# Moving the expert-weight preparation into the first trip, with new staging memory, and deepening the hidden-layer pipeline of the trip that has no attention

A Trainium2 kernel in raw Bass, reviewed for correctness before it was run.

## The reference

~~~python
import numpy as np
import jax
import jax.numpy as jnp
def _softmax(x, axis=-1):
    return jax.nn.softmax(x, axis=axis)
def _gelu(x):
    return jax.nn.gelu(x, approximate=True)
def _silu(x):
    return jax.nn.silu(x)
def _sigmoid(x):
    return jax.nn.sigmoid(x)
def _layernorm(x, axis=-1, eps=1e-05):
    m = jnp.mean(x, axis=axis, keepdims=True)
    v = jnp.var(x, axis=axis, keepdims=True)
    return (x - m) / jnp.sqrt(v + eps)
def _scatter_add(tgt, idx, src, axis=0):
    return tgt.at[idx].add(src)
def _segment_sum(src, seg, n):
    return jax.ops.segment_sum(src, seg, n)
kernel_name = 'mk_seq_postln_d1_jaxref_r8_4de9b0'
def setup_inputs(seed: int=0):
    np.random.seed(seed)
    _w = jnp.asarray
    def _L0_attn_setup():
        import jax, jax.numpy as jnp
        import numpy as np
        B, N, DIM = (4, 128, 128)
        HEADS, DH = (16, 64)
        INNER = HEADS * DH
        PROJ_H = max(16, DH // 8)
        TOP_K = 32
        TEMP = 1.0
        SCALE = DH ** (-0.5)
        LN_EPS = 1e-05
        def _soma_gate(token_feat, ln_g, ln_b, w1, b1, w2, b2):
            mu = token_feat.mean(axis=-1, keepdims=True)
            var = token_feat.var(axis=-1, keepdims=True)
            H = (token_feat - mu) * jax.lax.rsqrt(var + LN_EPS) * ln_g + ln_b
            h = jax.nn.gelu(H @ w1.T + b1, approximate=False)
            scores = (h @ w2.T + b2)[..., 0]
            scores = scores / (TEMP + 1e-12)
            topk_vals, topk_idx = jax.lax.top_k(scores, TOP_K)
            b_idx = jnp.arange(scores.shape[0])[:, None]
            scores = jnp.full_like(scores, -1000000000.0).at[b_idx, topk_idx].set(topk_vals)
            return jax.nn.sigmoid(scores)
        key = jax.random.key(seed)
        ks = jax.random.split(key, 9)
        s = 0.02
        return {'x': jax.random.normal(ks[0], (B, N, DIM), dtype=jnp.float32), 'w_qkv': jax.random.normal(ks[1], (3 * INNER, DIM), dtype=jnp.float32) * s, 'w_out': jax.random.normal(ks[2], (DIM, INNER), dtype=jnp.float32) * s, 'b_out': jnp.zeros((DIM,), dtype=jnp.float32), 'ln_g': jnp.ones((DH,), dtype=jnp.float32), 'ln_b': jnp.zeros((DH,), dtype=jnp.float32), 'w1': jax.random.normal(ks[3], (PROJ_H, DH), dtype=jnp.float32) * s, 'b1': jnp.zeros((PROJ_H,), dtype=jnp.float32), 'w2': jax.random.normal(ks[4], (1, PROJ_H), dtype=jnp.float32) * s, 'b2': jnp.zeros((1,), dtype=jnp.float32)}
    _L0_attn_in = _L0_attn_setup()
    def _L0_ffn_setup():
        import jax, jax.numpy as jnp
        import numpy as np
        EMB = 128
        HEADS = 16
        SEQ = 256
        LATENT = 64
        N_EXP = 8
        TOP_K = 2
        EXP_DIM = 256
        BATCH = 2
        EPS = 1e-06
        def _rmsnorm(x, g):
            return x * jax.lax.rsqrt(jnp.mean(x * x, axis=-1, keepdims=True) + EPS) * g
        def _mla(h, Wq, Wdkv, Wuk, Wuv, Wo):
            B, S, D = h.shape
            hd = D // HEADS
            q = (h @ Wq).reshape(B, S, HEADS, hd)
            c = h @ Wdkv
            k = (c @ Wuk).reshape(B, S, HEADS, hd)
            v = (c @ Wuv).reshape(B, S, HEADS, hd)
            scores = jnp.einsum('bqhd,bkhd->bhqk', q, k) / jnp.sqrt(jnp.asarray(hd, h.dtype))
            causal = jnp.tril(jnp.ones((S, S), bool))
            scores = jnp.where(causal, scores, jnp.asarray(-1000000000.0, h.dtype))
            a = jax.nn.softmax(scores, axis=-1)
            out = jnp.einsum('bhqk,bkhd->bqhd', a, v).reshape(B, S, D)
            return out @ Wo
        def _moe(h, gate_w, w1, w2):
            B, S, D = h.shape
            t = h.reshape(B * S, D)
            logits = t @ gate_w
            top_v, top_i = jax.lax.top_k(logits, TOP_K)
            gates = jax.nn.softmax(top_v, axis=-1)
            T = t.shape[0]
            combine = jnp.zeros((T, N_EXP), t.dtype).at[jnp.arange(T)[:, None], top_i].add(gates)
            hid = jax.nn.silu(jnp.einsum('td,edh->teh', t, w1))
            ye = jnp.einsum('teh,ehd->ted', hid, w2)
            out = jnp.einsum('te,ted->td', combine, ye)
            return out.reshape(B, S, D)
        key = jax.random.key(seed)
        ks = jax.random.split(key, 12)
        s = 0.02
        return {'x': jax.random.normal(ks[0], (BATCH, SEQ, EMB), jnp.float32), 'g1': jnp.ones((EMB,), jnp.float32), 'Wq': jax.random.normal(ks[1], (EMB, EMB), jnp.float32) * s, 'Wdkv': jax.random.normal(ks[2], (EMB, LATENT), jnp.float32) * s, 'Wuk': jax.random.normal(ks[3], (LATENT, EMB), jnp.float32) * s, 'Wuv': jax.random.normal(ks[4], (LATENT, EMB), jnp.float32) * s, 'Wo': jax.random.normal(ks[5], (EMB, EMB), jnp.float32) * s, 'g2': jnp.ones((EMB,), jnp.float32), 'gate_w': jax.random.normal(ks[6], (EMB, N_EXP), jnp.float32) * s, 'w1': jax.random.normal(ks[7], (N_EXP, EMB, EXP_DIM), jnp.float32) * s, 'w2': jax.random.normal(ks[8], (N_EXP, EXP_DIM, EMB), jnp.float32) * s}
    _L0_ffn_in = _L0_ffn_setup()
    _d = {'L0_attn_x': _L0_attn_in['x'], 'L0_attn_w_qkv': _L0_attn_in['w_qkv'], 'L0_attn_w_out': _L0_attn_in['w_out'], 'L0_attn_b_out': _L0_attn_in['b_out'], 'L0_attn_ln_g': _L0_attn_in['ln_g'], 'L0_attn_ln_b': _L0_attn_in['ln_b'], 'L0_attn_w1': _L0_attn_in['w1'], 'L0_attn_b1': _L0_attn_in['b1'], 'L0_attn_w2': _L0_attn_in['w2'], 'L0_attn_b2': _L0_attn_in['b2'], 'L0_ffn_g1': _L0_ffn_in['g1'], 'L0_ffn_Wq': _L0_ffn_in['Wq'], 'L0_ffn_Wdkv': _L0_ffn_in['Wdkv'], 'L0_ffn_Wuk': _L0_ffn_in['Wuk'], 'L0_ffn_Wuv': _L0_ffn_in['Wuv'], 'L0_ffn_Wo': _L0_ffn_in['Wo'], 'L0_ffn_g2': _L0_ffn_in['g2'], 'L0_ffn_gate_w': _L0_ffn_in['gate_w'], 'L0_ffn_w1': _L0_ffn_in['w1'], 'L0_ffn_w2': _L0_ffn_in['w2']}
    _x0 = _d['L0_attn_x']
    _d['L0_attn_x'] = jax.random.normal(jax.random.fold_in(jax.random.key(seed), 1), (8, 512, 128), dtype=_x0.dtype)
    del _x0
    return _d
def reference(L0_attn_x, L0_attn_w_qkv, L0_attn_w_out, L0_attn_b_out, L0_attn_ln_g, L0_attn_ln_b, L0_attn_w1, L0_attn_b1, L0_attn_w2, L0_attn_b2, L0_ffn_g1, L0_ffn_Wq, L0_ffn_Wdkv, L0_ffn_Wuk, L0_ffn_Wuv, L0_ffn_Wo, L0_ffn_g2, L0_ffn_gate_w, L0_ffn_w1, L0_ffn_w2):
    def _L0_attn_ref(x, w_qkv, w_out, b_out, ln_g, ln_b, w1, b1, w2, b2):
        import jax, jax.numpy as jnp
        import numpy as np
        B, N, DIM = (4, 128, 128)
        HEADS, DH = (16, 64)
        INNER = HEADS * DH
        PROJ_H = max(16, DH // 8)
        TOP_K = 32
        TEMP = 1.0
        SCALE = DH ** (-0.5)
        LN_EPS = 1e-05
        def _soma_gate(token_feat, ln_g, ln_b, w1, b1, w2, b2):
            mu = token_feat.mean(axis=-1, keepdims=True)
            var = token_feat.var(axis=-1, keepdims=True)
            H = (token_feat - mu) * jax.lax.rsqrt(var + LN_EPS) * ln_g + ln_b
            h = jax.nn.gelu(H @ w1.T + b1, approximate=False)
            scores = (h @ w2.T + b2)[..., 0]
            scores = scores / (TEMP + 1e-12)
            topk_vals, topk_idx = jax.lax.top_k(scores, TOP_K)
            b_idx = jnp.arange(scores.shape[0])[:, None]
            scores = jnp.full_like(scores, -1000000000.0).at[b_idx, topk_idx].set(topk_vals)
            return jax.nn.sigmoid(scores)
        Bx, Nx, _ = x.shape
        qkv = x @ w_qkv.T
        q, k, v = jnp.split(qkv, 3, axis=-1)
        to_heads = lambda t: t.reshape(Bx, Nx, HEADS, DH).transpose(0, 2, 1, 3)
        q, k, v = (to_heads(q), to_heads(k), to_heads(v))
        dots = jnp.einsum('bhid,bhjd->bhij', q, k) * SCALE
        q_mean = q.mean(axis=1)
        gate = _soma_gate(q_mean, ln_g, ln_b, w1, b1, w2, b2)
        dots = dots * (gate[:, None, :, None] * gate[:, None, None, :])
        attn = jax.nn.softmax(dots, axis=-1)
        out = jnp.einsum('bhij,bhjd->bhid', attn, v)
        out = out.transpose(0, 2, 1, 3).reshape(Bx, Nx, INNER)
        return out @ w_out.T + b_out
    def _L0_ffn_ref(x, g1, Wq, Wdkv, Wuk, Wuv, Wo, g2, gate_w, w1, w2):
        import jax, jax.numpy as jnp
        import numpy as np
        EMB = 128
        HEADS = 16
        SEQ = 256
        LATENT = 64
        N_EXP = 8
        TOP_K = 2
        EXP_DIM = 256
        BATCH = 2
        EPS = 1e-06
        def _rmsnorm(x, g):
            return x * jax.lax.rsqrt(jnp.mean(x * x, axis=-1, keepdims=True) + EPS) * g
        def _mla(h, Wq, Wdkv, Wuk, Wuv, Wo):
            B, S, D = h.shape
            hd = D // HEADS
            q = (h @ Wq).reshape(B, S, HEADS, hd)
            c = h @ Wdkv
            k = (c @ Wuk).reshape(B, S, HEADS, hd)
            v = (c @ Wuv).reshape(B, S, HEADS, hd)
            scores = jnp.einsum('bqhd,bkhd->bhqk', q, k) / jnp.sqrt(jnp.asarray(hd, h.dtype))
            causal = jnp.tril(jnp.ones((S, S), bool))
            scores = jnp.where(causal, scores, jnp.asarray(-1000000000.0, h.dtype))
            a = jax.nn.softmax(scores, axis=-1)
            out = jnp.einsum('bhqk,bkhd->bqhd', a, v).reshape(B, S, D)
            return out @ Wo
        def _moe(h, gate_w, w1, w2):
            B, S, D = h.shape
            t = h.reshape(B * S, D)
            logits = t @ gate_w
            top_v, top_i = jax.lax.top_k(logits, TOP_K)
            gates = jax.nn.softmax(top_v, axis=-1)
            T = t.shape[0]
            combine = jnp.zeros((T, N_EXP), t.dtype).at[jnp.arange(T)[:, None], top_i].add(gates)
            hid = jax.nn.silu(jnp.einsum('td,edh->teh', t, w1))
            ye = jnp.einsum('teh,ehd->ted', hid, w2)
            out = jnp.einsum('te,ted->td', combine, ye)
            return out.reshape(B, S, D)
        x = x + _mla(_rmsnorm(x, g1), Wq, Wdkv, Wuk, Wuv, Wo)
        x = x + _moe(_rmsnorm(x, g2), gate_w, w1, w2)
        return x
    x = L0_attn_x
    x = _layernorm(x + _L0_attn_ref(x, L0_attn_w_qkv, L0_attn_w_out, L0_attn_b_out, L0_attn_ln_g, L0_attn_ln_b, L0_attn_w1, L0_attn_b1, L0_attn_w2, L0_attn_b2), axis=-1)
    x = _layernorm(x + _L0_ffn_ref(x, L0_ffn_g1, L0_ffn_Wq, L0_ffn_Wdkv, L0_ffn_Wuk, L0_ffn_Wuv, L0_ffn_Wo, L0_ffn_g2, L0_ffn_gate_w, L0_ffn_w1, L0_ffn_w2), axis=-1)
    return x
_drawn_inputs = setup_inputs
def setup_inputs(seed=0):
    import zlib
    import numpy as np
    out = dict(_drawn_inputs(seed))
    spreads = {'L0_attn_b_out': (0.0, 0.1),
     'L0_attn_ln_g': (1.0, 0.6),
     'L0_attn_ln_b': (0.0, 0.8),
     'L0_attn_b1': (0.0, 0.8),
     'L0_ffn_g1': (1.0, 0.6),
     'L0_ffn_g2': (1.0, 0.6)}
    factors = {'L0_attn_w_qkv': 8.0,
     'L0_attn_w_out': 8.0,
     'L0_attn_w1': 8.0,
     'L0_attn_w2': 8.0,
     'L0_ffn_Wq': 8.0,
     'L0_ffn_Wdkv': 8.0,
     'L0_ffn_Wuk': 8.0,
     'L0_ffn_Wuv': 8.0,
     'L0_ffn_Wo': 8.0,
     'L0_ffn_gate_w': 4.802,
     'L0_ffn_w1': 4.219,
     'L0_ffn_w2': 4.203}
    for name, (base, spread) in spreads.items():
        noise = np.random.default_rng([zlib.crc32(name.encode()), seed]).standard_normal(out[name].shape)
        drawn = base * np.exp(spread * noise) if base else spread * noise
        out[name] = jnp.asarray(drawn.astype(out[name].dtype))
    for name, factor in factors.items():
        out[name] = (out[name] * factor).astype(out[name].dtype)
    return out
~~~

## The kernel before

This version passed the check below.

Parts that the change does not touch are left out, as marked.

~~~python
from contextlib import ExitStack
import numpy as np
import concourse.bass as bass
from concourse import mybir
ALU = mybir.AluOpType
ACT = mybir.ActivationFunctionType
AX = mybir.AxisListType.X
F32 = mybir.dt.float32
F32R = mybir.dt.float32r
BF16 = mybir.dt.bfloat16
NEG_MAX = float(np.finfo(np.float32).min)
ds = bass.ds
B, T, D = 8, 512, 128
P = 128
C = T // P
NC = B * C
H, DH = 16, 64
INNER = H * DH
NI = INNER // P
TOPK = 32
HB = P // TOPK
NH = B // HB
GH = 16
GR0 = 32
LN_EPS = 1e-5
RMS_EPS = 1e-6
MH, MD = 16, 8
LAT = 64
NG = MH // 4
R = 32
SHIFT = 3 * MD
NE, EH = 8, 256
BIG = -1e30
# ... lines 34 to 42 left out
def gated_attention(nc, keep, x, xT, wqkvT, woutT, b_out, ln_g, ln_b, w1gT, b1g, w2gT, b2g):
    X, ident, mhalf, r1 = keep["X"], keep["ident"], keep["mhalf"], keep["r1"]
    ctx = ExitStack()
    with ctx:
        def sb(name, shape, dt=F32):
            return ctx.enter_context(nc.sbuf_tensor(name, shape, dt))
        def sem(name):
            return ctx.enter_context(nc.semaphore(name))
        XT = sb("XT", [P, B * T])
        WQKV = sb("WQKV", [P, 3 * INNER])
        WOUT = sb("WOUT", [P, NI, D])
# ... lines 54 to 86 left out
        GR = sb("GR", [P, NC, 2 * TOPK + 1])
        SR = sb("SR", [P, NH, T])
# ... lines 89 to 91 left out
        QK = sb("QK", [P, 2 * NI, B * TOPK])
        V = sb("V", [P, NH, INNER])
        S0 = sb("S0", [P, NH, H, TOPK])
        mx = sb("mx", [P, NH, 6, H])
        BD = sb("BD", [P, H, P])
        BDT = sb("BDT", [P, H, P])
        OT = sb("OT", [P, NI, P])
# ... lines 99 to 109 left out
        bank = [ctx.enter_context(nc.psum_tensor(f"a{i}", [P, 512], F32)) for i in range(8)]
# ... lines 111 to 132 left out
        def _(sp):
# ... lines 134 to 140 left out
            for k in range(2):
                sp.dma_start(w1raw[DH * k:DH * k + DH, GR0 * k:GR0 * k + GH], w1gT).then_inc(ld_zero, 16)
                sp.dma_start(b1col[GR0 * k:GR0 * k + GH, :], b1g).then_inc(ld_zero, 16)
                sp.dma_start(w2col[GR0 * k:GR0 * k + GH, :], w2gT).then_inc(ld_zero, 16)
# ... lines 145 to 213 left out
        def _(pe):
            mm = nc.tensor.matmul
            pe.wait_ge(ld_gate, 16 * 5)
            pe.wait_ge(ld_zero, 16 * 6)
            mm(bank[7][0:64, 0:1], w1raw[:, :], bcol[:, :], start=True, stop=True).then_inc(cb_ps, 1)
            pe.wait_ge(wc_ready, 1)
            pe.wait_ge(consts, 1)
# ... lines 221 to 230 left out
            for j in range(B // 2):
# ... lines 232 to 237 left out
                if j >= 2:
                    pe.wait_ge(g_used, j - 1)
                mm(bank[6 + j % 2][0:64, :], ones64[:, :], sq[:, j % 2, :], start=True, stop=True).then_inc(g_ps, 1)
            for j in range(B // 2):
                pe.wait_ge(gelu, j + 1)
# ... lines 243 to 273 left out
            for n in range(NH):
                for k in range(2):
                    if n == 1:
                        pe.wait_ge(v_sb, k + 1)
                    mm(bank[6 + k][:, :], Xc[:, P * n:P * n + P],
                       WQKV[:, 2 * INNER + 512 * k:2 * INNER + 512 * k + 512], start=True, stop=True).then_inc(v_ps, 1)
            for i in range(NI):
                last = mm(bank[4][:, B * i:B * i + B], WQKV[:, 2 * INNER + P * i:2 * INNER + P * i + P], xm[:, :],
# ... lines 282 to 284 left out
            for i in range(NI):
                mm(bank[5][0:B, 0:D], vmT[:, i, :], WOUT[:, i, :], start=(i == 0), stop=False)
            mm(bank[5][0:B, 0:D], ones8[:, :], bout[:, :], start=False, stop=True).then_inc(base_ps, 1)
            pe.wait_ge(base_sb, 1)
            for b in range(B):
# ... lines 290 to 335 left out
        def _(act):
            A = nc.scalar.activation
# ... lines 338 to 347 left out
            for j in range(B // 2):
                act.wait_ge(hpre, j + 1)
                A(hid[:, j, :], hid[:, j, :], ACT.Gelu, bias=cbias[:, :]).then_inc(gelu, 1)
            act.wait_ge(sc_sb, 1)
            A(gv[:, :], scores[:, :], ACT.Sigmoid).then_inc(sig, 1)
# ... lines 353 to 389 left out
        def _(dve):
            V_ = nc.vector
# ... lines 392 to 407 left out
            for j in range(B // 2):
                dve.wait_ge(g_ps, j + 1)
                V_.tensor_scalar(var[:, j, :], bank[6 + j % 2][0:64, :], LN_EPS, None, ALU.add).then_inc(g_used, 1)
            for j in range(B // 2):
                dve.wait_ge(std_ready, j + 1)
                own(V_.reciprocal(var[:, j, :], var[:, j, :]))
                V_.tensor_tensor(hid[:, j, :], bank[2 + j][0:64, :], var[:, j, :], ALU.mult).then_inc(hpre, 1)
            dve.wait_ge(sc_ps, 1)
            ins = V_.tensor_scalar(scores[:, :], bank[0][0:B, :], b2col[:, :], None, ALU.add)
# ... lines 417 to 425 left out
            own(V_.tensor_tensor(pos[:, :], pos[:, :], mask[:, :], ALU.mult))
            V_.tensor_scalar(slot[:, :], pos[:, :], -1.0, None, ALU.add).then_inc(slot_ready, 1)
            dve.wait_ge(slotT_ps, 1)
            V_.tensor_copy(slotT[:, :, :], bank[1][:, 0:B * C].rearrange("p (c b) -> p b c", b=B))
# ... lines 430 to 451 left out
            for i in range(NI // 2):
                dve.wait_ge(qk_ps, i + 1)
                V_.tensor_scalar(QK[:, 2 * i:2 * i + 2, :], bank[i % 4][:, :].rearrange("p (k t) -> p k t", k=2),
                                 DH ** -0.5, None, ALU.mult).then_inc(q_sb, 1)
            dve.wait_ge(vm_ps, 1)
            V_.tensor_copy(vmT[:, :, :], bank[4][:, 0:NI * B].rearrange("p (i b) -> p i b", b=B)).then_inc(vm_sb, 1)
# ... lines 458 to 464 left out
            for n in range(NH):
# ... lines 466 to 473 left out
                own(V_.tensor_reduce(m, S0[:, n, :, :], AX, ALU.max))
                V_.tensor_scalar(m, m, 0.0, None, ALU.max).then_inc(s_shift, 1)
                dve.wait_ge(s_shift, 2 * n + 1)
                V_.tensor_tensor(S0[:, n, :, :], S0[:, n, :, :], m.unsqueeze(2).broadcast_to([P, H, TOPK]),
                                 ALU.subtract).then_inc(s_shift, 1)
                dve.wait_ge(em, n + 1)
                dve.wait_ge(s_exp, n + 1)
# ... lines 481 to 495 left out
            def offset(b):
                dve.wait_ge(rstd_ready, b + 1)
                cs = slice(C * b, C * b + C)
                V_.scalar_tensor_tensor(out=off[:, cs], in0=mv[:, cs, 0], scalar=-1.0, in1=rs[:, cs],
                                        op0=ALU.mult, op1=ALU.mult).then_inc(off_ready, 1)
                own(V_.tensor_tensor(sqr[:, cs], rs[:, cs], rs[:, cs], ALU.mult))
                own(V_.tensor_tensor(sqr[:, cs], sqr[:, cs], mv[:, cs, 1], ALU.mult))
                V_.tensor_scalar(ve[:, cs], sqr[:, cs], RMS_EPS, None, ALU.add).then_inc(ms_ready, 1)
            for b in range(B):
                dve.wait_ge(at_ps, b + 1)
# ... lines 506 to 514 left out
                own(last)
                V_.tensor_scalar(ve[:, C * b:C * b + C], mv[:, C * b:C * b + C, 1], LN_EPS, None,
                                 ALU.add).then_inc(ve_ready, 1)
                if b:
                    offset(b - 1)
            offset(B - 1)
            dve.wait_ge(r1_ready, B)
SCORE_STEPS, WEIGHT_STEPS = 12, 12
SCORES = ([(c, h, 2) for c in (0, 1) for h in (0, 2)] + [(c, h, 1) for c in (2, 3) for h in range(4)])
WEIGHTS = ([(c, h, 1) for c in (0, 1) for h in range(4)] + [(c, h, 2) for c in (2, 3) for h in (0, 2)])
WEIGHED = [4, 8, 10, 12]
ADD_LAG = 4
UNIT_SLOTS = [18, 19, 20, 22, 23, 25, 26, 27, 29, 30, 31, 33, 34, 35, 37, 38, 39, 41, 42, 44, 45, 46]
SPARE = ("turn", "attnT", "project", "tokensT", "logits", "shiftT", "keys", "queries", "nextT", "qkv")
def order_of_trip():
    steps = []
    at = {
        0: [("here", "shift", 1)],
        1: [("here", "keys", 3)],
        2: [("here", "queries", 3), ("here", "place", 3)],
        3: [("here", "shiftT", 1), ("end", "add", NE - 1)],
        4: [("rest", "turn", 0), ("end", "norm", 0)],
        5: [("rest", "turn", 1)],
        6: [("ahead", "next", 0), ("rest", "turn", 2)],
        7: [("rest", "turn", 3), ("end", "norm root", 0)],
        8: [("ahead", "nextT", 0)],
        9: [("rest", "attnT", 0), ("end", "result", 0)],
        10: [("ahead", "qkv", 0), ("ahead", "parts", 0)],
        11: [("rest", "project", 0), ("rest", "statistics", 0)],
        12: [("rest", "moments", 0), ("ahead", "qkv", 1), ("here", "shift", 2),
             ("ahead", "parts", 1)],
        13: [("rest", "root", 0), ("ahead", "qkv", 2), ("ahead", "parts", 2)],
        14: [("rest", "scale", 0), ("rest", "residuals", 0)],
        15: [("here", "shiftT", 2)],
        16: [("rest", "tokensT", 0), ("rest", "split", 0)],
        17: [("ahead", "qkv", 3), ("ahead", "parts", 3)],
        18: [("rest", "logits", 0), ("rest", "rank", 0), ("ahead", "values", 0)],
        19: [("ahead", "keys", 4), ("rest", "compare", 0)],
        20: [("ahead", "queries", 4), ("ahead", "place", 4), ("rest", "count", 0)],
        21: [("rest", "combine", 0)],
        24: [("here", "shift", 3)],
        25: [("ahead", "keys", 5)],
        26: [("ahead", "queries", 5), ("ahead", "place", 5)],
        27: [("here", "shiftT", 3)],
        30: [("ahead", "values", 1)],
        36: [("ahead", "shift", 4)],
        37: [("ahead", "keys", 6)],
        38: [("ahead", "queries", 6), ("ahead", "place", 6)],
        39: [("ahead", "shiftT", 4)],
        42: [("ahead", "values", 2)],
    }
    units = [("hidden", 0)]
    for e in range(NE):
        units += [("hidden", k) for k in (2 * e + 1, 2 * e + 2) if k < 2 * NE - 1]
        units += [("hidden", 2 * NE - 1)] * (e == NE - 2) + [("down", e)]
    lagging = []
    def unit():
        if units:
            what = units.pop(0)
            steps.append(("rest",) + what)
            lagging.append([what, 0])
        for item in list(lagging):
            item[1] += 1
            if item[1] == 2:
                steps.append(("rest", {"hidden": "gate", "down": "sum"}[item[0][0]], item[0][1]))
                if item[0][0] == "hidden":
                    lagging.remove(item)
            elif item[1] == ADD_LAG:
                if item[0][1] < NE - 1:
                    steps.append(("rest", "add", item[0][1]))
                lagging.remove(item)
    for slot in range(NG * WEIGHT_STEPS):
        n = slot + 2 * SCORE_STEPS
        steps.append(("here", "weight", slot))
        part = "here" if n < NG * SCORE_STEPS else "ahead"
        steps.append((part, "score", n))
        if slot % SCORE_STEPS == 0 and slot:
            before = "here" if n - 1 < NG * SCORE_STEPS else "ahead"
            steps.append((before, "maximum", n - 1))
        elif slot % SCORE_STEPS:
            steps.append((part, "maximum", n - 1))
        g, k = divmod(slot, WEIGHT_STEPS)
        for c in range(C):
            if (k - 1) % WEIGHT_STEPS == WEIGHED[c] % WEIGHT_STEPS and slot > 1:
                done = C * g + c - (C if k == 1 else 0)
                steps.append(("here", "value", done))
# ... lines 601 to 611 left out
def causal_attention_and_experts(nc, keep, g2, gate_w, w1, w2, out):
# ... lines 613 to 616 left out
    with ctx:
        def sb(name, shape, dt=F32):
            return ctx.enter_context(nc.sbuf_tensor(name, shape, dt))
        def sem(name):
            return ctx.enter_context(nc.semaphore(name))
# ... lines 622 to 634 left out
        shift = sb("shift", [P, C, 4, 2], F32R)
        shiftT = sb("shiftT", [4 * 2, 2, T], F32R)
        prob = sb("prob", [P, 2, 4, T])
        oT = sb("oT", [P, NG, T])
        rden = sb("rden", [P, C, MH])
        attn = sb("attn", [P, C, D])
        attnT = sb("attnT", [P, T])
        x2 = sb("x2", [P, C, D])
        prod = sb("prod", [P, 2, C, D])
# ... lines 644 to 646 left out
        st3, mv3, ve3, rs3 = sb("st3", [P, C, 6]), sb("mv3", [P, C, 2]), sb("ve3", [P, C]), sb("rs3", [P, C])
        lg, lgx, ex = sb("lg", [P, C, NE]), sb("lgx", [P, C, NE]), sb("ex", [P, C, NE])
        before, equal = sb("before", [P, C, NE, NE]), sb("equal", [P, C, NE, NE])
        rank, top1 = sb("rank", [P, C, NE]), sb("top1", [P, C])
        wsum, wrec = sb("wsum2", [P, C]), sb("wrec", [P, C])
        comb = sb("comb", [P, C, NE])
        hid = sb("hid2", [P, 2, 2, T])
        tanh = sb("tanh", [P, 2, T])
        vstage = sb("vstage", [P, C, D])
        tTh, tTl = sb("tTh", [P, T], F32R), sb("tTl", [P, T], F32R)
        acc = sb("acc", [P, C, D])
        outb = sb("outb", [P, C, D])
        w1raw = prob[:, 0, :, :].rearrange("p a t -> p (a t)").rearrange("p (e h) -> p e h", e=NE)
        psS = ctx.enter_context(nc.psum_tensor("psS", [P, 2, 512], F32))
        psW = ctx.enter_context(nc.psum_tensor("psW", [P, 2, 512], F32))
        psV = ctx.enter_context(nc.psum_tensor("psV", [P, 512], F32))
        psHid = ctx.enter_context(nc.psum_tensor("psHid", [P, 512], F32))
        psY = ctx.enter_context(nc.psum_tensor("psY", [P, 512], F32))
        spare = ctx.enter_context(nc.psum_tensor("spare", [P, 512], F32))
        names = """ld_e const w_ps w_ready xr_ready spare_full spare_read v_placed qpad_in s_ps max_ready
            shift_ready shift_in st_ps exp_ready masked pv_done oT_sb high_ready prod_ready prod_used both_ready ms2_ready r2_ready t_ready
            tT_split lg_shift lg_exp comb_ready hid_ps tanh_ready hid_ready y_ps y_used ve3_ready rs3_ready
            out_ready out_done own_pool own_dve steps_dve steps_pool""".split()
        s = {n: sem(n) for n in names}
        full = order_of_trip()
        kinds = [[step[1:] for step in full if step[0] in parts] for parts in
                 (("ahead",), ("here", "ahead"), ("here", "rest", "ahead"), ("here", "rest", "end", "ahead"),
                  ("here", "rest", "end"), ("rest", "end"), ("end",))]
        uses = [sum(step[0] in SPARE for step in steps) for steps in kinds]
        def run(eng, trip, chain=None, meanwhile=None):
            used = 0
            for b in range(-1, 2):
                if b == 0 and meanwhile:
                    meanwhile()
                trip(kinds[b + 1], b, used)
                used += uses[b + 1]
            if chain:
                before, chain.n = chain.base + chain.n, 0
            with eng.Fori(2, B - 1) as b:
                if chain:
                    chain.base = before + (b - 2) * OWN_PER_TRIP
                trip(kinds[3], b, used + (b - 2) * uses[3])
            used += (B - 3) * uses[3]
            if chain:
                assert chain.n == OWN_PER_TRIP, chain.n
                chain.base, chain.n = before + (B - 3) * OWN_PER_TRIP, 0
            for b in range(B - 1, B + 2):
                trip(kinds[b - B + 5], b, used)
                used += uses[b - B + 5]
        def counter(steps, used):
            place = {step: used + i + 1 for i, step in enumerate(t for t in steps if t[0] in SPARE)}
            return lambda what, n=0: place[what, n]
        def projection_bank(steps, n):
            return spare if ("weight", 0) in steps else (spare, psV, psHid, psY)[n]
        def hidden_bank(steps, n):
            return (psHid[:, :], 1) if ("weight", 0) in steps else ((psHid[:, :], psW[:, 0, :])[n % 2], 2)
        def wait(eng, name, count):
            if not isinstance(count, int) or count > 0:
                eng.wait_ge(s[name], count)
        out_v = out.rearrange("b (c p) d -> p (b c) d", p=P)
        block = ctx.enter_context(nc.Block())
        @block.sync
        def _(sp):
            sp.dma_start(g2c[:, :], g2).then_inc(s["ld_e"], 16)
            sp.dma_start(wgate[:, :], gate_w).then_inc(s["ld_e"], 16)
            sp.dma_start(w1raw, w1.rearrange("e d h -> d e h")).then_inc(s["ld_e"], 16)
            sp.dma_start(wexp2[:, :, :, :], w2.rearrange("e (k p) d -> p e k d", p=P)).then_inc(s["ld_e"], 16)
            def trip(steps, b, used):
                use = counter(steps, used)
                for what, n in steps:
                    if what == "place":
                        sp.wait_ge(s["spare_read"], use("queries", n))
                        wait(sp, "st_ps", WEIGHT_STEPS * (NG * b + n - 3))
                        for a in range(4):
                            rows = slice(R * a, R * a + R)
                            sp.dma_start(qpad[rows, 4 * (n % NG) + a, :].bitcast(F32),
                                         qT[rows, n % NG, :].bitcast(F32)).then_inc(s["qpad_in"], 16)
                    elif what == "shiftT":
                        sp.wait_ge(s["spare_read"], use("shiftT", n))
                        wait(sp, "s_ps", SCORE_STEPS * (NG * b + n + 1))
                        for a in range(4):
                            row = R * a + SHIFT
                            sp.dma_start(qpad[row:row + 2, 4 * (n % NG) + a, :].bitcast(F32),
                                         shiftT[2 * a:2 * a + 2, n % 2, :].bitcast(F32)).then_inc(s["shift_in"], 16)
                    elif what == "result":
                        sp.wait_ge(s["out_ready"], b - 1)
                        sp.dma_start(out_v[:, ds(C * (b - 2), C), :], outb[:, :, :]).then_inc(s["out_done"], 16)
            run(sp, trip)
            sp.wait_ge(s["out_done"], 16 * B + 16)
        @block.gpsimd
        def _(pool):
            own = Chain(pool, s["own_pool"])
            own(pool.memset(va[:, :, :, :], 0.0))
            own(pool.memset(va[:, :, :, MD:MD + 1], 1.0))
            def trip(steps, b, used):
                use = counter(steps, used)
                m = b - 1
                for what, n in steps:
                    if what == "values":
                        pool.wait_ge(s["spare_read"], use("qkv", C - 1))
                        wait(pool, "pv_done", NG * C * b + C * n + C)
                        if not isinstance(b, int):
                            pool.sem_inc(s["steps_pool"], 1)
                        for c in range(C):
# ... lines 751 to 784 left out
        def _(pe):
            mm, tr = nc.tensor.matmul, nc.tensor.transpose
            mm(psS[:, 0, 0:2 * D], wd[:, :], wu[:, :, :], start=True, stop=True).then_inc(s["w_ps"], 1)
            pe.wait_ge(s["w_ready"], 1)
            def trip(steps, b, used):
                use = counter(steps, used)
                m = b - 1
                for what, n in steps:
# ... lines 793 to 801 left out
                    elif what == "qkv":
                        mm(projection_bank(steps, n)[:, 0:3 * D], xrT[:, P * n:P * n + P], wqkv[:, :], start=True,
                           stop=True).then_inc(s["spare_full"], 1)
                    elif what in ("keys", "queries"):
                        stack = ks if what == "keys" else qs
                        h = 4 * (n % NG)
                        for c in range(C):
# ... lines 809 to 811 left out
                    elif what == "turn":
# ... lines 813 to 816 left out
                        last.then_inc(s["spare_full"], 1)
                    elif what == "attnT":
                        for c in range(C):
                            last = tr(spare[:, P * c:P * c + P], attn[:, c, :], ident[:, :])
                        last.then_inc(s["spare_full"], 1)
                    elif what == "project":
                        for c in range(C):
                            last = mm(spare[:, D * c:D * c + D], attnT[:, P * c:P * c + P], wo[:, :], start=True,
                                      stop=True)
                        last.then_inc(s["spare_full"], 1)
                    elif what == "tokensT":
                        pe.wait_ge(s["t_ready"], m + 1)
                        for c in range(C):
                            last = tr(spare[:, P * c:P * c + P], t[:, c, :], ident[:, :])
                        last.then_inc(s["spare_full"], 1)
                    elif what == "logits":
                        for c in range(C):
                            last = mm(spare[:, NE * c:NE * c + NE], tT[:, P * c:P * c + P], wgate[:, :], start=True,
                                      stop=True)
                        last.then_inc(s["spare_full"], 1)
                    elif what == "hidden":
                        e, k = divmod(n, 2)
                        dst, back = hidden_bank(steps, n)
                        if n == 0:
                            pe.wait_ge(s["tT_split"], m + 1)
                        else:
                            wait(pe, "hid_ready", 2 * NE * m + n + 1 - back)
                        for i, (w, v) in enumerate(((w1h, tTh), (w1h, tTl), (w1l, tTh))):
                            last = mm(dst, w[:, e, P * k:P * k + P], v[:, :], start=(i == 0), stop=(i == 2))
                        last.then_inc(s["hid_ps"], 1)
                    elif what == "down":
                        pe.wait_ge(s["hid_ready"], 2 * NE * m + 2 * n + 2)
                        if n:
                            pe.wait_ge(s["y_used"], NE * m + n)
                        for c in range(C):
                            for k in range(2):
                                last = mm(psY[:, D * c:D * c + D], hid[:, n % 2, k, P * c:P * c + P],
                                          wexp2[:, n, k, :], start=(k == 0), stop=(k == 1))
                        last.then_inc(s["y_ps"], 1)
                    elif what == "score":
                        u, i = divmod(n, SCORE_STEPS)
                        g = u % NG
                        c, first, heads = SCORES[i]
                        if i == 0:
                            pe.wait_ge(s["qpad_in"], 64 * (NG * b + u + 1))
# ... lines 862 to 899 left out
        def _(act):
            A = nc.scalar.activation
            def trip(steps, b, used):
                use = counter(steps, used)
                m = b - 1
                for what, n in steps:
# ... lines 906 to 909 left out
                    elif what == "parts":
# ... lines 911 to 920 left out
                        A(vstage[:, n, :], src[:, 2 * D:3 * D], ACT.Copy).then_inc(s["high_ready"], 1)
                    elif what == "attnT":
                        A(attnT[:, :], spare[:, :], ACT.Copy).then_inc(s["spare_read"], 1)
                    elif what == "keys":
                        wait(act, "st_ps", WEIGHT_STEPS * (NG * b + n - 3))
                        A(kT[:, n % NG, :], spare[:, :], ACT.Copy).then_inc(s["spare_read"], 1)
                    elif what == "queries":
                        wait(act, "qpad_in", 64 * (NG * b + n - 3))
                        A(qT[:, n % NG, :], spare[:, :], ACT.Copy).then_inc(s["spare_read"], 1)
                    elif what == "shiftT":
                        wait(act, "shift_in", 64 * (NG * b + n - 1))
                        A(shiftT[:, n % 2, :], spare[0:8, :], ACT.Copy).then_inc(s["spare_read"], 1)
                    elif what == "tokensT":
                        A(tTh[:, :], spare[:, :], ACT.Copy)
                        A(tT[:, :], spare[:, :], ACT.Copy).then_inc(s["spare_read"], 1)
                    elif what == "combine":
                        act.wait_ge(s["lg_shift"], m + 1)
                        A(ex[:, :, :], lgx[:, :, :], ACT.Exp).then_inc(s["lg_exp"], 1)
                    elif what == "hidden":
                        act.wait_ge(s["hid_ps"], 2 * NE * m + n + 1)
                        A(tanh[:, n % 2, :], hidden_bank(steps, n)[0], ACT.Tanh, scale=0.5).then_inc(s["tanh_ready"], 1)
                    elif what == "heads":
                        act.wait_ge(s["pv_done"], NG * C * b + C * n + C)
                        if n == 0 and ("turn", 0) in steps:
                            act.wait_ge(s["spare_full"], use("turn", C - 1))
                        A(oT[:, n, :], psV[:, :], ACT.Copy).then_inc(s["oT_sb"], 1)
                    elif what == "weight":
                        g, i = divmod(n, WEIGHT_STEPS)
                        kc, first, heads = WEIGHTS[i]
                        if n == 0 and isinstance(b, int) and b == 0:
                            act.wait_ge(s["w_ready"], 2)
                        if first == 0:
                            wait(act, "pv_done", NG * C * b + C * g + kc - 1)
                        act.wait_ge(s["st_ps"], NG * WEIGHT_STEPS * b + n + 1)
                        skip = P * kc - min(P * kc, 256)
                        width = T - P * kc
                        src = psW[:, n % 2, :].rearrange("p (j t) -> p j t", j=heads)[:, :, skip:skip + width]
                        A(prob[:, kc % 2, first:first + heads, P * kc:T], src, ACT.Exp).then_inc(s["exp_ready"], 1)
            run(act, trip)
        @block.vector
        def _(dve):
            V = nc.vector
            own = Chain(dve, s["own_dve"])
            def trip(steps, b, used):
                use = counter(steps, used)
                m = b - 1
                for what, n in steps:
                    if what == "next":
                        for c in range(C):
                            last = V.tensor_scalar(xr[:, c, :], X[:, ds(C * (b + 1) + c, 1), :],
                                                   r1[:, ds(C * (b + 1) + c, 1)], None, ALU.mult)
                        last.then_inc(s["xr_ready"], 1)
                    elif what == "parts":
                        dve.wait_ge(s["high_ready"], C * (b + 1) + n + 1)
                        src = projection_bank(steps, n)
                        q, k = (src[:, D * i:D * i + D].rearrange("p (h m) -> p h m", m=MD) for i in range(2))
                        V.tensor_tensor(qs[:, n, :, 2 * MD:3 * MD], q, qs[:, n, :, 0:MD].bitcast(F32), ALU.subtract)
                        V.tensor_tensor(ks[:, n, :, MD:2 * MD], k, ks[:, n, :, 0:MD].bitcast(F32),
                                        ALU.subtract).then_inc(s["spare_read"], 1)
                    elif what == "maximum":
                        u, i = divmod(n, SCORE_STEPS)
                        c, first, heads = SCORES[i]
                        dve.wait_ge(s["s_ps"], NG * SCORE_STEPS * b + n + 1)
                        src = psS[:, n % 2, :].rearrange("p (j t) -> p j t", j=heads)[:, :, 0:P * (c + 1)]
                        V.tensor_reduce(negmax[:, u % 2, c, first:first + heads], src, AX, ALU.max,
                                        negate=True).then_inc(s["max_ready"], 1)
                    elif what == "shift":
                        dve.wait_ge(s["max_ready"], SCORE_STEPS * (NG * b + n + 1))
                        own(V.tensor_copy(shift[:, :, :, 0], negmax[:, n % 2, :, :]))
                        V.tensor_tensor(shift[:, :, :, 1], negmax[:, n % 2, :, :], shift[:, :, :, 0].bitcast(F32),
                                        ALU.subtract).then_inc(s["shift_ready"], 1)
                    elif what == "turn":
                        dve.wait_ge(s["spare_full"], use("turn", n))
                        src = spare[:, :].rearrange("p (h r) -> p h r", r=R)
                        own(V.reciprocal(rden[:, n, :], src[:, :, MD]))
                        V.tensor_tensor(attn[:, n, :].rearrange("p (h m) -> p h m", m=MD), src[:, :, 0:MD],
                                        rden[:, n, :].unsqueeze(2).broadcast_to([P, MH, MD]),
                                        ALU.mult).then_inc(s["spare_read"], 1)
                    elif what == "statistics":
                        dve.wait_ge(s["spare_full"], use("project"))
# ... lines 1001 to 1020 left out
                    elif what == "split":
                        dve.wait_ge(s["spare_read"], use("tokensT"))
                        V.tensor_tensor(tTl[:, :], tT[:, :], tTh[:, :].bitcast(F32),
                                        ALU.subtract).then_inc(s["tT_split"], 1)
                    elif what == "rank":
                        dve.wait_ge(s["spare_full"], use("logits"))
# ... lines 1027 to 1030 left out
                        V.tensor_tensor(lgx[:, :, :], lg[:, :, :], top1[:, :].unsqueeze(2).broadcast_to([P, C, NE]),
                                        ALU.subtract).then_inc(s["lg_shift"], 1)
                    elif what == "compare":
                        other = lg[:, :, :].unsqueeze(2).broadcast_to([P, C, NE, NE])
# ... lines 1035 to 1042 left out
                    elif what == "combine":
# ... lines 1044 to 1048 left out
                        V.tensor_tensor(comb[:, :, :], rank[:, :, :],
                                        wrec[:, :].unsqueeze(2).broadcast_to([P, C, NE]),
                                        ALU.mult).then_inc(s["comb_ready"], 1)
                    elif what == "gate":
                        e, k = divmod(n, 2)
# ... lines 1054 to 1056 left out
                        V.scalar_tensor_tensor(out=hid[:, e % 2, k, :], in0=tanh[:, n % 2, :], scalar=1.0,
                                               in1=hidden_bank(steps, n)[0], op0=ALU.add, op1=ALU.mult).then_inc(s["hid_ready"], 1)
                    elif what == "sum":
                        if n == 0:
# ... lines 1061 to 1063 left out
                        V.tensor_tensor(prod[:, n % 2, :, :], psY[:, :].rearrange("p (c d) -> p c d", d=D),
                                        comb[:, :, n:n + 1].broadcast_to([P, C, D]), ALU.mult).then_inc(s["y_used"], 1)
                    elif what == "norm":
                        dve.wait_ge(s["prod_used"], NE * m)
# ... lines 1068 to 1073 left out
                        own(last)
                        V.tensor_scalar(ve3[:, :], mv3[:, :, 1], LN_EPS, None, ALU.add).then_inc(s["ve3_ready"], 1)
                    elif what == "result":
                        dve.wait_ge(s["rs3_ready"], m)
                        dve.wait_ge(s["out_done"], 16 * m)
                        for c in range(C):
                            last = V.tensor_scalar(outb[:, c, :], acc[:, c, :], mv3[:, c, 0:1], rs3[:, c:c + 1],
                                                   ALU.subtract, ALU.mult)
                        last.then_inc(s["out_ready"], 1)
            own(V.memset(ks[:, :, :, :].bitcast(F32), 0.0))
            V.memset(ks[:, :, :, SHIFT:SHIFT + 2].bitcast(F32), 1.0)
            dve.wait_ge(s["w_ps"], 1)
            V.tensor_scalar(wqkv[:, D:3 * D], psS[:, 0, 0:2 * D], g1c[:, :], None, ALU.mult)
            V.tensor_scalar(wqkv[:, 0:D], wqkv[:, 0:D], g1c[:, :], MD ** -0.5, ALU.mult,
                            ALU.mult).then_inc(s["w_ready"], 1)
            V.memset(qs[:, :, :, :].bitcast(F32), 0.0).then_inc(s["const"], 1)
            dve.wait_ge(s["const"], 1)
            def expert_weights():
                dve.wait_ge(s["ld_e"], 64)
                V.tensor_scalar(w1raw, w1raw, g2c[:, :], None, ALU.mult)
                V.tensor_scalar(wexp2[:, :, :, :], wexp2[:, :, :, :], 0.5, None, ALU.mult)
                V.memset(outb[:, 0, 0:1], 0.0).then_inc(s["out_done"], 16)
                own(V.tensor_scalar(wgate[:, :], wgate[:, :], g2c[:, :], None, ALU.mult))
                own(V.tensor_copy(w1h[:, :, :], w1raw))
                V.tensor_tensor(w1l[:, :, :], w1raw, w1h[:, :, :].bitcast(F32), ALU.subtract).then_inc(s["w_ready"], 1)
            run(dve, trip, own, expert_weights)
OWN_PER_TRIP = 21
PER_TRIP = 0
INPUTS = ["x", "xT", "wqkvT", "woutT", "b_out", "ln_g", "ln_b", "w1gT", "b1g", "w2gT", "b2g"]
INPUTS2 = ["g2", "gate_w", "w1", "w2"]
def program(nc, ins, out):
    with ExitStack() as ctx:
        def sb(name, shape, dt=F32):
            return ctx.enter_context(nc.sbuf_tensor(name, shape, dt))
        keep = {
            "X": sb("X", [P, NC, D]),
            "qpad": sb("qpad", [P, MH, T], F32R),
            "ident": sb("ident", [P, P]),
# ... lines 1112 to 1124 left out
def kernel(**inputs):
# ... lines 1126 to 1154 left out
    for name, v in laid.items():
        arrays[f"in_{name}"] = v = np.ascontiguousarray(v)
        ins[name] = nc.dram_tensor(f"in_{name}", v.shape, mybir.dt.from_np(v.dtype), kind="ExternalInput").ap()
    out = nc.dram_tensor("out", tokens.shape, F32, kind="ExternalOutput").ap()
# ... lines 1159 to 1162 left out
~~~

## The change

The expert weights used to be loaded and scaled before trip 0, and they held up its first exponentials because the raw `w1` was staged in `prob`. The change stages `w1` in `hid`, which is idle until trip 1, and spreads the scaling and high/low split over four "prepare" steps inside trip 0. In the trip that runs only the last batch's experts, the idle score and weight banks join `psHid`. Four hidden products can then be in flight there, and a separate unit order issues them further ahead.

~~~diff
--- before.py
+++ after.py
@@ -525,9 +525,9 @@
 WEIGHED = [4, 8, 10, 12]
 ADD_LAG = 4
 UNIT_SLOTS = [18, 19, 20, 22, 23, 25, 26, 27, 29, 30, 31, 33, 34, 35, 37, 38, 39, 41, 42, 44, 45, 46]
 SPARE = ("turn", "attnT", "project", "tokensT", "logits", "shiftT", "keys", "queries", "nextT", "qkv")
-def order_of_trip():
+def order_of_trip(alone=False):
     steps = []
     at = {
         0: [("here", "shift", 1)],
         1: [("here", "keys", 3)],
@@ -537,37 +537,37 @@
         5: [("rest", "turn", 1)],
         6: [("ahead", "next", 0), ("rest", "turn", 2)],
         7: [("rest", "turn", 3), ("end", "norm root", 0)],
         8: [("ahead", "nextT", 0)],
-        9: [("rest", "attnT", 0), ("end", "result", 0)],
+        9: [("first", "prepare", 0), ("rest", "attnT", 0), ("end", "result", 0)],
         10: [("ahead", "qkv", 0), ("ahead", "parts", 0)],
         11: [("rest", "project", 0), ("rest", "statistics", 0)],
         12: [("rest", "moments", 0), ("ahead", "qkv", 1), ("here", "shift", 2),
              ("ahead", "parts", 1)],
         13: [("rest", "root", 0), ("ahead", "qkv", 2), ("ahead", "parts", 2)],
         14: [("rest", "scale", 0), ("rest", "residuals", 0)],
         15: [("here", "shiftT", 2)],
-        16: [("rest", "tokensT", 0), ("rest", "split", 0)],
+        16: [("first", "prepare", 1), ("rest", "tokensT", 0), ("rest", "split", 0)],
         17: [("ahead", "qkv", 3), ("ahead", "parts", 3)],
         18: [("rest", "logits", 0), ("rest", "rank", 0), ("ahead", "values", 0)],
         19: [("ahead", "keys", 4), ("rest", "compare", 0)],
         20: [("ahead", "queries", 4), ("ahead", "place", 4), ("rest", "count", 0)],
         21: [("rest", "combine", 0)],
         24: [("here", "shift", 3)],
         25: [("ahead", "keys", 5)],
-        26: [("ahead", "queries", 5), ("ahead", "place", 5)],
+        26: [("first", "prepare", 2), ("ahead", "queries", 5), ("ahead", "place", 5)],
         27: [("here", "shiftT", 3)],
         30: [("ahead", "values", 1)],
         36: [("ahead", "shift", 4)],
         37: [("ahead", "keys", 6)],
         38: [("ahead", "queries", 6), ("ahead", "place", 6)],
-        39: [("ahead", "shiftT", 4)],
+        39: [("first", "prepare", 3), ("ahead", "shiftT", 4)],
         42: [("ahead", "values", 2)],
     }
-    units = [("hidden", 0)]
+    units = []
     for e in range(NE):
-        units += [("hidden", k) for k in (2 * e + 1, 2 * e + 2) if k < 2 * NE - 1]
-        units += [("hidden", 2 * NE - 1)] * (e == NE - 2) + [("down", e)]
+        upto = min(2 * NE, 2 * e + (4 if alone or e == NE - 2 else 3))
+        units += [("hidden", k) for k in range(sum(u[0] == "hidden" for u in units), upto)] + [("down", e)]
     lagging = []
     def unit():
         if units:
             what = units.pop(0)
@@ -655,9 +655,9 @@
         vstage = sb("vstage", [P, C, D])
         tTh, tTl = sb("tTh", [P, T], F32R), sb("tTl", [P, T], F32R)
         acc = sb("acc", [P, C, D])
         outb = sb("outb", [P, C, D])
-        w1raw = prob[:, 0, :, :].rearrange("p a t -> p (a t)").rearrange("p (e h) -> p e h", e=NE)
+        w1raw = hid[:, :, :, :].rearrange("p a k t -> p (a k t)").rearrange("p (e h) -> p e h", e=NE)
         psS = ctx.enter_context(nc.psum_tensor("psS", [P, 2, 512], F32))
         psW = ctx.enter_context(nc.psum_tensor("psW", [P, 2, 512], F32))
         psV = ctx.enter_context(nc.psum_tensor("psV", [P, 512], F32))
         psHid = ctx.enter_context(nc.psum_tensor("psHid", [P, 512], F32))
@@ -669,10 +669,11 @@
             out_ready out_done own_pool own_dve steps_dve steps_pool""".split()
         s = {n: sem(n) for n in names}
         full = order_of_trip()
         kinds = [[step[1:] for step in full if step[0] in parts] for parts in
-                 (("ahead",), ("here", "ahead"), ("here", "rest", "ahead"), ("here", "rest", "end", "ahead"),
+                 (("ahead",), ("here", "ahead", "first"), ("here", "rest", "ahead"), ("here", "rest", "end", "ahead"),
                   ("here", "rest", "end"), ("rest", "end"), ("end",))]
+        kinds[5] = [step[1:] for step in order_of_trip(alone=True) if step[0] in ("rest", "end")]
         uses = [sum(step[0] in SPARE for step in steps) for steps in kinds]
         def run(eng, trip, chain=None, meanwhile=None):
             used = 0
             for b in range(-1, 2):
@@ -698,20 +699,22 @@
             return lambda what, n=0: place[what, n]
         def projection_bank(steps, n):
             return spare if ("weight", 0) in steps else (spare, psV, psHid, psY)[n]
         def hidden_bank(steps, n):
-            return (psHid[:, :], 1) if ("weight", 0) in steps else ((psHid[:, :], psW[:, 0, :])[n % 2], 2)
+            return (psHid[:, :], 1) if ("weight", 0) in steps else (
+                (psHid[:, :], psW[:, 0, :], psW[:, 1, :], psS[:, 0, :])[n % 4], 4)
         def wait(eng, name, count):
             if not isinstance(count, int) or count > 0:
                 eng.wait_ge(s[name], count)
         out_v = out.rearrange("b (c p) d -> p (b c) d", p=P)
         block = ctx.enter_context(nc.Block())
         @block.sync
         def _(sp):
-            sp.dma_start(g2c[:, :], g2).then_inc(s["ld_e"], 16)
-            sp.dma_start(wgate[:, :], gate_w).then_inc(s["ld_e"], 16)
-            sp.dma_start(w1raw, w1.rearrange("e d h -> d e h")).then_inc(s["ld_e"], 16)
-            sp.dma_start(wexp2[:, :, :, :], w2.rearrange("e (k p) d -> p e k d", p=P)).then_inc(s["ld_e"], 16)
+            def expert_weights():
+                sp.dma_start(g2c[:, :], g2).then_inc(s["ld_e"], 16)
+                sp.dma_start(wgate[:, :], gate_w).then_inc(s["ld_e"], 16)
+                sp.dma_start(w1raw, w1.rearrange("e d h -> d e h")).then_inc(s["ld_e"], 16)
+                sp.dma_start(wexp2[:, :, :, :], w2.rearrange("e (k p) d -> p e k d", p=P)).then_inc(s["ld_e"], 16)
             def trip(steps, b, used):
                 use = counter(steps, used)
                 for what, n in steps:
                     if what == "place":
@@ -730,9 +733,9 @@
                                          shiftT[2 * a:2 * a + 2, n % 2, :].bitcast(F32)).then_inc(s["shift_in"], 16)
                     elif what == "result":
                         sp.wait_ge(s["out_ready"], b - 1)
                         sp.dma_start(out_v[:, ds(C * (b - 2), C), :], outb[:, :, :]).then_inc(s["out_done"], 16)
-            run(sp, trip)
+            run(sp, trip, meanwhile=expert_weights)
             sp.wait_ge(s["out_done"], 16 * B + 16)
         @block.gpsimd
         def _(pool):
             own = Chain(pool, s["own_pool"])
@@ -829,8 +832,10 @@
                         for c in range(C):
                             last = tr(spare[:, P * c:P * c + P], t[:, c, :], ident[:, :])
                         last.then_inc(s["spare_full"], 1)
                     elif what == "logits":
+                        if isinstance(b, int) and b == 1:
+                            pe.wait_ge(s["w_ready"], 2)
                         for c in range(C):
                             last = mm(spare[:, NE * c:NE * c + NE], tT[:, P * c:P * c + P], wgate[:, :], start=True,
                                       stop=True)
                         last.then_inc(s["spare_full"], 1)
@@ -946,10 +951,8 @@
                         A(oT[:, n, :], psV[:, :], ACT.Copy).then_inc(s["oT_sb"], 1)
                     elif what == "weight":
                         g, i = divmod(n, WEIGHT_STEPS)
                         kc, first, heads = WEIGHTS[i]
-                        if n == 0 and isinstance(b, int) and b == 0:
-                            act.wait_ge(s["w_ready"], 2)
                         if first == 0:
                             wait(act, "pv_done", NG * C * b + C * g + kc - 1)
                         act.wait_ge(s["st_ps"], NG * WEIGHT_STEPS * b + n + 1)
                         skip = P * kc - min(P * kc, 256)
@@ -976,8 +979,20 @@
                         q, k = (src[:, D * i:D * i + D].rearrange("p (h m) -> p h m", m=MD) for i in range(2))
                         V.tensor_tensor(qs[:, n, :, 2 * MD:3 * MD], q, qs[:, n, :, 0:MD].bitcast(F32), ALU.subtract)
                         V.tensor_tensor(ks[:, n, :, MD:2 * MD], k, ks[:, n, :, 0:MD].bitcast(F32),
                                         ALU.subtract).then_inc(s["spare_read"], 1)
+                    elif what == "prepare":
+                        if n == 0:
+                            dve.wait_ge(s["ld_e"], 64)
+                            V.tensor_scalar(wgate[:, :], wgate[:, :], g2c[:, :], None, ALU.mult)
+                            own(V.tensor_scalar(w1raw, w1raw, g2c[:, :], None, ALU.mult))
+                        elif n == 1:
+                            V.tensor_scalar(wexp2[:, :, :, :], wexp2[:, :, :, :], 0.5, None, ALU.mult)
+                        elif n == 2:
+                            own(V.tensor_copy(w1h[:, :, :], w1raw))
+                        else:
+                            V.tensor_tensor(w1l[:, :, :], w1raw, w1h[:, :, :].bitcast(F32),
+                                            ALU.subtract).then_inc(s["w_ready"], 1)
                     elif what == "maximum":
                         u, i = divmod(n, SCORE_STEPS)
                         c, first, heads = SCORES[i]
                         dve.wait_ge(s["s_ps"], NG * SCORE_STEPS * b + n + 1)
@@ -1087,17 +1102,10 @@
             V.tensor_scalar(wqkv[:, 0:D], wqkv[:, 0:D], g1c[:, :], MD ** -0.5, ALU.mult,
                             ALU.mult).then_inc(s["w_ready"], 1)
             V.memset(qs[:, :, :, :].bitcast(F32), 0.0).then_inc(s["const"], 1)
             dve.wait_ge(s["const"], 1)
-            def expert_weights():
-                dve.wait_ge(s["ld_e"], 64)
-                V.tensor_scalar(w1raw, w1raw, g2c[:, :], None, ALU.mult)
-                V.tensor_scalar(wexp2[:, :, :, :], wexp2[:, :, :, :], 0.5, None, ALU.mult)
-                V.memset(outb[:, 0, 0:1], 0.0).then_inc(s["out_done"], 16)
-                own(V.tensor_scalar(wgate[:, :], wgate[:, :], g2c[:, :], None, ALU.mult))
-                own(V.tensor_copy(w1h[:, :, :], w1raw))
-                V.tensor_tensor(w1l[:, :, :], w1raw, w1h[:, :, :].bitcast(F32), ALU.subtract).then_inc(s["w_ready"], 1)
-            run(dve, trip, own, expert_weights)
+            V.memset(outb[:, 0, 0:1], 0.0).then_inc(s["out_done"], 16)
+            run(dve, trip, own)
 OWN_PER_TRIP = 21
 PER_TRIP = 0
 INPUTS = ["x", "xT", "wqkvT", "woutT", "b_out", "ln_g", "ln_b", "w1gT", "b1g", "w2gT", "b2g"]
 INPUTS2 = ["g2", "gate_w", "w1", "w2"]
~~~

## The check

The check is the build for the chip, then a run in the instruction-level simulator with its race detector on. The run must end, and the outputs must be finite and agree with the reference within bounds. The ways it can end:

A. it passes
B. a data race: two accesses to the same memory (SBUF, PSUM or DRAM) that nothing orders, a PSUM bank conflict among them
C. a semaphore race: a wait that different increments can meet, or an increment or clear that is not ordered with a wait and can change what the wait sees
D. deadlock or hang: instructions wait on each other for ever, whether the build finds the cycle, the simulator stops, or the run times out
E. NaN or inf turns up in an output or on the way
F. wrong values: finite, but they differ from the reference by more than the check allows
G. a read of memory that was never written or still holds another tile's data, or an access out of bounds
H. the build refuses the kernel: no space, an operand or instruction that the hardware rules do not allow, or a check of the builder such as low-precision accumulation
I. the chip stops the program with an error

## The review, before the run

**Staging in `hid`.** `hid` holds 2·2·512 = 2048 floats per partition and `w1raw` needs 8·256 = 2048, so the view fits. SP writes it after trip -1, and nothing has touched `hid` before that. DVE waits `ld_e >= 64`, which is four DMAs of 16. The last read is prepare 3 in trip 0. The first gate write is in trip 1, behind `tanh_ready`, which follows PE's `w_ready >= 2`. Safe.

**Prepared weights.** `wgate`, `wexp2`, `w1h` and `w1l` are all written before the increment that takes `w_ready` to 2. PE waits for that at `logits` of b = 1. The in-place `w1raw` scaling and the `w1h` copy are each chained with `own` before they are read. The ACT wait that was removed only protected `prob`, which is no longer staging. Safe.

**Counts.** "prepare" is not in `SPARE`, so `uses` does not move. The extra `own` calls are in trip 0, before `chain.n` is reset, so the loop trip still has 21. The dummy `out_done` increment is still made once. SP reaches the loads after trip -1, which needs no expert weights, so DVE's wait at slot 9 of trip 0 cannot deadlock.

**Unit order.** With `alone=False` the new formula gives h0–h2, d0, h3, h4, d1, …, h13–h15, d6, d7, the same as before. With `alone=True` it gives h0–h3, d0, h4, h5, d1, …, h14, h15, d6, d7. `down` 0 waits for two gates whose products are already issued, so there is no cycle.

**PSUM in trip 8 (m = 7).** Hidden n uses `psHid`, `psW` 0, `psW` 1 or `psS` 0 by n % 4. Each is its own 2 KiB bank. The attention reads of `psW` and `psS` finish before `tT_split`, through the dependency chain of batch 7. Reuse waits for `hid_ready >= 16m + n - 3`, so gate n-4 has read the bank. Safe.

**`tanh`, the place that deserves the least trust.** The buffer is still `sb("tanh", [P, 2, T])`. ACT writes `tanh[:, n % 2, :]` after only `act.wait_ge(s["hid_ps"], 2 * NE * m + n + 1)`. DVE reads it in the gate as `in0=tanh[:, n % 2, :]`. ACT never waits for `hid_ready`.

The slot was protected indirectly by PE's wait before each hidden product, `2 * NE * m + n + 1 - back`. With `back` 1 or 2, `hid_ps` for product n implied that gate n-2 was done, which is exactly what two buffers need. The change returns `back` = 4 and leaves `tanh` at two.

With m = 7, 2·NE·m = 112:
- h1, h2 and h3 wait for `hid_ready` 110, 111 and 112, all met by the previous batch.
- ACT's tanh 2 waits only for `hid_ps` 115 and then overwrites `tanh[:, 0, :]`.
- Gate 0, which reads that slot, raises `hid_ready` to 113. Nothing before tanh 2 waits for 113.
- ACT order does not help. The step near there is `combine`, which waits for `lg_shift`, raised by `rank` before gate 0.
- DVE runs `compare` before gate 0, so ACT can plausibly get there first.
- It repeats later: h4 follows `down` 0, which waits for 114 (gates 0 and 1), while tanh 4 overwrites what gate 2 reads.

The Trainium skill's "Trainium Architecture — The Big Picture" says engines run their own streams and are ordered only by semaphores. ACT's write and DVE's read are therefore unordered. If the overwrite wins, the gate multiplies by another product's tanh, giving finite wrong values for the last batch, but the detector should report the pair first.

**Other reuse.** `hid` has two expert slots, and gates 0–3 fill both. Gate 4 needs `down` 0, which precedes h4 on PE. Its wait is in lines not shown and unchanged. `psY` is still guarded by `y_used`. Numerics are unchanged.

Chances: A 6%, B 85%, C 1%, D 2%, E 1%, F 3%, G 1%, H 1%, I 0%.

Forecast: B

## The result

The version failed with a data race.

~~~text
RaceCondition: Single-core race (core 0)
WRITE(tanh) without proper synchronization with prior op READ(tanh) which is DVE instruction #1322, but this WRITE is only synchronized with DVE instructions through #1315.
Prior Instruction I-7057 : DVE TensorScalarPtr wait:S[tanh_ready]>=113 out=[dt.float32@hid2_set:[[2048, 128], [1, 512]]] in=[dt.float32@tanh_set:[[1024, 128], [1, 512]], 1, dt.float32@psHid_set:[[512, 128], [1, 512]]] op0=AluOpType.add reverse0=False op1=AluOpType.mult reverse1=False apply_transpose=False is_tensor_scalar_addr=False is_scalar_tensor_tensor=True is_tensor_tensor_scan=False negate_second_output=False  update:S[hid_ready]++1
Current Instruction I-5711 : ACT Activation wait:S[hid_ps]>=115 out=[dt.float32@tanh_set:[[1024, 128], [1, 512]]] in=[dt.float32@psW_set+512:[[1024, 128], [1, 512]], 0, 0.5, 0] func=ActivationFunctionType.Tanh  update:S[tanh_ready]++1
~~~

## The repair

A later version passed the same check. Against the failing version:

~~~diff
--- before.py
+++ after.py
@@ -936,18 +936,19 @@
                         wait(act, "shift_in", 64 * (NG * b + n - 1))
                         A(shiftT[:, n % 2, :], spare[0:8, :], ACT.Copy).then_inc(s["spare_read"], 1)
                     elif what == "tokensT":
                         A(tTh[:, :], spare[:, :], ACT.Copy)
                         A(tT[:, :], spare[:, :], ACT.Copy).then_inc(s["spare_read"], 1)
                     elif what == "combine":
                         act.wait_ge(s["lg_shift"], m + 1)
                         A(ex[:, :, :], lgx[:, :, :], ACT.Exp).then_inc(s["lg_exp"], 1)
                     elif what == "hidden":
+                        wait(act, "hid_ready", 2 * NE * m + n - 1)
                         act.wait_ge(s["hid_ps"], 2 * NE * m + n + 1)
                         A(tanh[:, n % 2, :], hidden_bank(steps, n)[0], ACT.Tanh, scale=0.5).then_inc(s["tanh_ready"], 1)
                     elif what == "heads":
                         act.wait_ge(s["pv_done"], NG * C * b + C * n + C)
                         if n == 0 and ("turn", 0) in steps:
                             act.wait_ge(s["spare_full"], use("turn", C - 1))
                         A(oT[:, n, :], psV[:, :], ACT.Copy).then_inc(s["oT_sb"], 1)
                     elif what == "weight":
                         g, i = divmod(n, WEIGHT_STEPS)
~~~

## Why

**The lines.** `hidden_bank` is used in two ways. It says which PSUM bank holds hidden product n, and its second value, `back`, says how far PE may run ahead of the gates. In the trip without attention the change raised that value from 2 to 4, by adding `psW[:, 1, :]` and `psS[:, 0, :]`. PE applies it in `wait(pe, "hid_ready", 2 * NE * m + n + 1 - back)`.

The buffer behind those products did not grow: `tanh = sb("tanh", [P, 2, T])`. ACT writes `tanh[:, n % 2, :]` after waiting for `hid_ps` alone. DVE reads that slot in the gate and then raises `hid_ready`. No ACT line shown waits for `hid_ready`, so the two `tanh` slots relied on PE's waits: this one, and for some products the one before an earlier `down`.

**The arithmetic.** The affected trip is b = 8, so m = 7 and 2·NE·m = 112.

- The ACT wait `S[hid_ps]>=115` is 112 + n + 1, so n = 2. Its source `psW_set+512` is `psW[:, 1, :]`, the bank for n % 4 = 2. Its target is `tanh` slot 0.
- The DVE wait `S[tanh_ready]>=113` is 112 + n + 1, so n = 0. It is gate 0, which reads `tanh` slot 0 and `psHid`. Its completion takes `hid_ready` to 113.
- Before the change, product 2 waited for `hid_ready` ≥ 112 + 2 + 1 − 2 = 113. So `hid_ps` reaching 115 implied that gate 0 had finished, and tanh 2 was ordered after it.
- After the change it waits for 112 + 2 + 1 − 4 = 111, which the previous batch already meets. Tanh 2 can then be issued with gate 0 still pending.

The detector says this: the read is DVE instruction #1322, and the write is ordered behind DVE only through #1315.

**What did not cause it.** The `alone` unit order is not needed for this pair, since both orders issue products 0 to 2 before `down` 0. It puts one more product ahead of each of `down` 0 to `down` 5, product 3 among them. The four banks are separate from one another and are protected by the same wait at distance 4. Staging `w1raw` in `hid`, the "prepare" steps and the moved `w_ready` wait take no part. Trips with attention have `back` = 1, which is stricter than two slots need.

**The repair.** One line was added: `wait(act, "hid_ready", 2 * NE * m + n - 1)`. For m = 7 and n = 2 it waits for 113, the increment made by gate 0 itself. In general it says that gate n − 2, the last reader of the slot, has completed.

For m = 0 the counts for n = 0 and 1 are −1 and 0, and the helper `wait` skips them. In attention trips the line is already implied by PE's waits, for n = 0 by the one before the previous batch's last `down`. PE may still run four products ahead in trip 8, while ACT stays at most two slots ahead of the gates.

This is a cure. It orders the write after the completion of the conflicting read, and the repaired version passed the check.

**Not settled.** The message reports one pair. By the same counts tanh 3 against gate 1, and tanh 4 against gate 2, lack this guard too, but the failing run names neither. Which step is DVE #1315 is not shown; PE's wait for `tT_split` before product 0 is one source of ordering before gate 0. The run does not show that any value was actually overwritten. Giving `tanh` four slots to match `back` should also keep this pair apart, since tanh 2 and gate 0 would then use different slots, if SBUF has room for them; not run.

## On a chip

Yes, it could do harm: the Trainium skill's "Trainium Architecture — The Big Picture" says the engines run in parallel, ordered only by semaphores, and that unsynchronised access to the same memory is a real hazard. If ACT ran ahead, gate 0 could multiply its product by one plus the tanh of product 2, giving finite wrong values in the last batch. Whether chip timing would let ACT win is not shown.

## The review in hindsight

The review chose B and named the pair the tool reported, with the same count of 115 on `hid_ps`. The review's 113 is the `hid_ready` count that gate 0 makes, while the 113 in the message is gate 0's wait on `tanh_ready`. The deciding step was to ask what had protected each buffer before the change: "The slot was protected indirectly by PE's wait before each hidden product". It then compared the new `back` of 4 with the two slots of `tanh`, rather than only with the four banks that `back` was raised for.

One supporting remark is right in its conclusion but looser than the code allows. "The step near there is `combine`" treats `combine` as something that might stand before tanh 2 on ACT. The printed tables put `combine` in slot 21, and the third entry of `UNIT_SLOTS` is 20. If one unit is issued per listed slot, `combine` comes after tanh 2 and could not have protected it at all. That would only strengthen the conclusion.

## What to carry to other kernels

When a pipeline is deepened, list every buffer that one item passes through, not only the one that gained slots. A wait placed for one buffer may be the only guard on a shallower buffer further down. For each writer, compute the count that proves the last reader of its slot is done, and check that some wait on the path to that writer still reaches it. Here two slots needed gate n − 2, and the new wait proved only gate n − 4.
